# A change to a kernel

A Trainium2 kernel in Tile. Each change is traced through the code before it is run; then its result is given, and at the end why.

## The inputs

From the reference program:

~~~python
kernel_name = 'mk_macaron_d1_jaxref_r8_0ca6c4'
~~~

The reference program's inputs, by name, type and shape:

~~~text
L0_attn_x: float32 [8, 512, 128]
L0_attn_Wq: float32 [128, 128]
L0_attn_bq: float32 [128]
L0_attn_Wk: float32 [128, 128]
L0_attn_bk: float32 [128]
L0_attn_Wv: float32 [128, 128]
L0_attn_bv: float32 [128]
L0_attn_gamma: float32 [128]
L0_attn_beta: float32 [128]
L0_ffn_ln_gamma: float32 [128]
L0_ffn_ln_beta: float32 [128]
L0_ffn_router_w: float32 [8, 128]
L0_ffn_gate_up_w: float32 [8, 768, 128]
L0_ffn_down_w: float32 [8, 128, 384]
L0_ffn_shared_gate_up_w: float32 [256, 128]
L0_ffn_shared_down_w: float32 [128, 128]
~~~

## The kernel

This version passes the check below. Lines that stand in the diff are not repeated here, as marked.

~~~python
from contextlib import ExitStack
import concourse.bass as bass
import concourse.tile as tile
from concourse import mybir
from concourse.masks import make_identity
from concourse._compat import with_exitstack
F32 = mybir.dt.float32
F16 = mybir.dt.float16
U32 = mybir.dt.uint32
I32 = mybir.dt.int32
AF = mybir.ActivationFunctionType
ALU = mybir.AluOpType
AX = mybir.AxisListType
P = 128
H = 128
NB = 8
W = 4
NE = 8
NF = 3
FF = NF * P
EW = 3 * FF
TOPK = 32
EPS = 1e-5
NEG_SLOPE = 0.01
TINY = 2.0**-126
TAKEN = -3.0e38
NG = 2
GB = NB // NG
GW = GB * W
GT = GW * P
NT = 2 * GT // P + NE - 1
NTP = (NT + 3) // 4 * 4
# ... lines 33 to 39 stand in the diff
@with_exitstack
def kernel_body(
    ctx: ExitStack,
    tc: tile.TileContext,
    x: bass.AP,
    wqkvT: bass.AP,
    bqk: bass.AP,
    bv: bass.AP,
    attn_gamma: bass.AP,
    attn_beta: bass.AP,
    ffn_gb: bass.AP,
    router_wT: bass.AP,
    expert_w: bass.AP,
    sh_gate_upT: bass.AP,
    sh_downT: bass.AP,
    out: bass.AP,
):
    nc = tc.nc
    x_t = x.rearrange("b (w p) h -> b p w h", p=P)
    out_t = out.rearrange("b (w p) h -> b p w h", p=P)
    const = ctx.enter_context(tc.tile_pool(name="const", bufs=1))
    wts = ctx.enter_context(tc.tile_pool(name="wts", bufs=1))
    xpool = ctx.enter_context(tc.tile_pool(name="xpool", bufs=NB))
    grp = ctx.enter_context(tc.tile_pool(name="grp", bufs=2))
    one = ctx.enter_context(tc.tile_pool(name="one", bufs=1))
    front = ctx.enter_context(tc.tile_pool(name="front", bufs=GB))
    attn = ctx.enter_context(tc.tile_pool(name="attn", bufs=GB))
    work = ctx.enter_context(tc.tile_pool(name="work", bufs=2))
    small = ctx.enter_context(tc.tile_pool(name="small", bufs=2 * GB))
    hid = ctx.enter_context(tc.tile_pool(name="hid", bufs=3))
    gat = ctx.enter_context(tc.tile_pool(name="gat", bufs=4))
    ps_gu = ctx.enter_context(tc.tile_pool(name="ps_gu", bufs=3, space=bass.MemoryType.PSUM))
    ps_t = ctx.enter_context(tc.tile_pool(name="ps_t", bufs=1, space=bass.MemoryType.PSUM))
    ps_y = ctx.enter_context(tc.tile_pool(name="ps_y", bufs=1, space=bass.MemoryType.PSUM))
    ps_m = ctx.enter_context(tc.tile_pool(name="ps_m", bufs=3, space=bass.MemoryType.PSUM))
    dram = ctx.enter_context(tc.tile_pool(name="dram", bufs=1, space=bass.MemoryType.DRAM))
    xs = [xpool.tile([P, W, H], F32, tag="x", name=f"x_{b}") for b in range(NB)]
    for b in range(GB):
        nc.sync.dma_start(xs[b], x_t[b])
    gb = const.tile([P, 2], F32, tag="gb", name="gb")
    nc.sync.dma_start(gb, ffn_gb)
    rwT = const.tile([P, NE], F32, tag="rwT", name="rwT")
    nc.sync.dma_start(rwT, router_wT)
    gus = wts.tile([P, 2, P], F32, tag="gus", name="gu_sh")
# ... lines 84 to 89 stand in the diff
    bv_sb = const.tile([P, 1, H], F32, tag="bv", name="bv_sb")
# ... lines 91 to 98 stand in the diff
        nc.sync.dma_start(bqk_sb, bqk)
        nc.sync.dma_start(bv_sb[:, 0, :], bv.to_broadcast([P, H]))
        nc.sync.dma_start(ga_sb[:, 0, :], attn_gamma.to_broadcast([P, H]))
        nc.sync.dma_start(be_sb[:, 0, :], attn_beta.to_broadcast([P, H]))
    ident = const.tile([P, P], F32, tag="ident", name="ident")
    make_identity(nc, ident)
    mhalf = const.tile([P, GW], F32, tag="mhalf", name="mhalf")
    nc.gpsimd.memset(mhalf, -0.5)
    ones = const.tile([P, P], F32, tag="ones", name="ones")
    nc.gpsimd.memset(ones, 1.0)
    before = const.tile([P, P], F32, tag="before", name="before")
    nc.gpsimd.memset(before, 1.0)
    nc.gpsimd.affine_select(
        before, before, [[1, P]], ALU.is_gt, 0.0, base=0, channel_multiplier=-1
    )
    tri = const.tile([P, NE, NE], F32, tag="tri", name="tri")
    nc.gpsimd.memset(tri, 1.0)
    nc.gpsimd.affine_select(
        tri, tri, [[1, NE], [-1, NE]], ALU.is_ge, 0.0, base=0, channel_multiplier=0
    )
    zero = const.tile([1, H], F32, tag="zero", name="zero")
    nc.gpsimd.memset(zero, 0.0)
    def iota(name, shape, pattern, base=0, channel_multiplier=0, dtype=F32):
        t = const.tile(shape, dtype, tag=name, name=name)
        nc.gpsimd.iota(
            t, pattern, base=base, channel_multiplier=channel_multiplier,
            allow_small_or_imprecise_dtypes=True,
        )
        return t
    rev8 = iota("rev8", [P, 1, NE], [[0, 1], [-1, NE]], base=NE)
    lane = iota("lane", [P, 1, P], [[0, 1], [1, P]])
    tno = iota("tno", [P, 1, NTP], [[0, 1], [1, NTP]])
    fills = iota("fills", [P, 1, GW], [[0, 1], [P, GW]])
    toks = const.tile([P, 2, GW, 1], F16, tag="toks", name="toks")
    for k in range(2):
        sign = 1 - 2 * k
        nc.gpsimd.iota(
            toks[:, k], [[sign * P, GW], [0, 1]], base=sign, channel_multiplier=sign,
            allow_small_or_imprecise_dtypes=True,
        )
    spare = iota("spare", [P, NTP], [[P, NTP]], base=1 + 2 * GT, channel_multiplier=1)
    PAD = GW // 2
    csum = []
    for i in range(2):
        t = const.tile([P, PAD + GW, NE], F32, tag=f"cs{i}", name=f"csum_{i}")
        nc.gpsimd.memset(t[:, 0:PAD, :], 0.0)
        csum.append(t)
    def stats(src, name):
        st = small.tile([P, W, 6], F32, tag="st", name=f"st{name}")
        mv = small.tile([P, W, 2], F32, tag="mv", name=f"mv{name}")
        for w in range(W):
            nc.vector.bn_stats(st[:, w, :], src[:, w, :])
        for w in range(W):
            nc.vector.bn_aggr(mv[:, w, :], st[:, w, :])
        return mv
    def scales(mv, name, factor=1.0, eps=EPS):
        ve = small.tile([P, W], F32, tag="ve", name=f"ve{name}")
        nc.gpsimd.tensor_scalar(ve, mv[:, :, 1], factor, eps, ALU.mult, ALU.add)
        rstd = small.tile([P, W], F32, tag="rstd", name=f"rstd{name}")
        nc.gpsimd.tensor_tensor(rstd, ve, mhalf[:, 0:W], ALU.pow)
        return rstd
    def shifts(mv, rstd, name):
        nb = small.tile([P, W], F32, tag="nb", name=f"nb{name}")
        nc.vector.scalar_tensor_tensor(nb, mv[:, :, 0], -1.0, rstd, ALU.mult, ALU.mult)
        return nb
    def normalize(dst, src, mv, rstd):
        for w in range(W):
            nc.vector.tensor_scalar(
                dst[:, w, :], src[:, w, :], mv[:, w, 0:1], rstd[:, w : w + 1],
                ALU.subtract, ALU.mult,
            )
    def normalize_act(dst, src, rstd, nb):
        for w in range(W):
            nc.scalar.activation(
                dst[:, w, :], src[:, w, :], AF.Identity,
                bias=nb[:, w : w + 1], scale=rstd[:, w : w + 1],
            )
    def transposed(src, name, n=W):
        tp = ps_m.tile([P, W, P], F32, tag="m", name=name)
        for w in range(n):
            nc.tensor.transpose(tp[:, w, :], src[:, w, :], ident)
        return tp
    routed = {}
    class Routing:
        pass
    def begin(key, g):
        r = routed[key, g] = Routing()
        r.rows = dram.tile([1 + GT, H], F32, tag=f"n{key}{g}", name=f"rows_{key}_{g}")
        r.ys = dram.tile([1 + 2 * GT + NTP * P, H], F32, tag=f"y{key}{g}", name=f"ys_{key}_{g}")
# ... lines 188 to 194 stand in the diff
        nm = f"_{key}_{b}"
        mv = stats(xb, nm)
# ... lines 197 to 211 stand in the diff
        for w in range(W):
            nc.tensor.matmul(lg[:, w, 0:NE], nT[:, w, :], rwT, start=True, stop=True)
# ... lines 214 to 219 stand in the diff
        pg = ps_m.tile([P, W, P], F32, tag="m", name=f"pgs_{key}_{b}")
        nc.tensor.matmul(pg, gus[:, 0, :], nT, start=True, stop=True)
        yield 0.6
        s = work.tile([P, W, P], F32, tag="ss", name=f"ss_{key}_{b}")
        nc.scalar.activation(s, pg, AF.Silu)
        pu = ps_m.tile([P, W, P], F32, tag="m", name=f"pus_{key}_{b}")
        nc.tensor.matmul(pu, gus[:, 1, :], nT, start=True, stop=True)
        yield 0.6
        nc.vector.tensor_tensor(s, pu, s, ALU.mult)
        yield 0.7
        ysh = ps_m.tile([P, W, H], F32, tag="m", name=f"ysh_{key}_{b}")
        for w in range(W):
            nc.tensor.matmul(ysh[:, w, :], s[:, w, :], dns, start=True, stop=True)
        yield 0.6
        nc.vector.tensor_tensor(xb, ysh, xb, ALU.add)
        yield 0.7
    def route(key, g):
        r = routed[key, g]
        lgs = r.lgs
        full = [P, GW, NE]
        def big(tag):
            return one.tile(full, F32, tag=tag, name=f"{tag}_{key}_{g}")
        def col(tag):
            return one.tile([P, GW, 1], F32, tag=tag, name=f"{tag}_{key}_{g}")
        mx, sm, m0, m1, i0 = (col(t) for t in ("mx", "sm", "m0", "m1", "i0"))
        pr, eq, o0, o1 = (big(t) for t in ("pr", "eq", "o0", "o1"))
        nc.vector.tensor_reduce(mx[:, :, 0], lgs, AX.X, ALU.max)
        yield 0.32
        nc.vector.tensor_tensor(pr, lgs, mx.to_broadcast(full), ALU.subtract)
        yield 0.32
        nc.scalar.activation(pr, pr, AF.Exp)
        nc.vector.tensor_reduce(sm[:, :, 0], pr, AX.X, ALU.add)
        yield 0.32
        nc.vector.reciprocal(sm, sm)
        yield 0.32
        nc.vector.tensor_tensor(pr, pr, sm.to_broadcast(full), ALU.mult)
        yield 0.32
        nc.vector.scalar_tensor_tensor(pr, pr, TINY, pr, ALU.is_ge, ALU.mult)
        yield 0.32
        def first(o, m):
            nc.vector.tensor_reduce(m[:, :, 0], pr, AX.X, ALU.max)
            yield 0.32
            nc.vector.tensor_tensor(eq, pr, m.to_broadcast(full), ALU.is_equal)
            yield 0.32
            nc.vector.tensor_tensor(eq, eq, rev8.to_broadcast(full), ALU.mult)
            yield 0.32
            nc.vector.tensor_reduce(i0[:, :, 0], eq, AX.X, ALU.max)
            yield 0.32
            nc.vector.tensor_tensor(
                o, rev8.to_broadcast(full), i0.to_broadcast(full), ALU.is_equal
            )
            yield 0.32
        yield from first(o0, m0)
# ... lines 273 to 278 stand in the diff
        yield 0.32
        nc.vector.tensor_copy(a[:, PAD:, :], own)
        yield 0.32
        step = 1
        while step < GW:
            nc.vector.tensor_tensor(
                c[:, PAD:, :], a[:, PAD:, :], a[:, PAD - step : PAD + GW - step, :], ALU.add
            )
            yield 0.32
            a, c = c, a
            step *= 2
        yield 1.0
        rank = ps_m.tile([P, W, P], F32, tag="m", name=f"rank_{key}_{g}")
        rank = rank.rearrange("p a b -> p (a b)")[:, 0 : (GW + 1) * NE]
# ... lines 293 to 298 stand in the diff
        nc.vector.tensor_copy(cnt[:, :, 0], rank[:, GW, :])
        yield 0.2
        nc.vector.tensor_tensor(
            cmp, cnt.to_broadcast([P, NE, GW]), fills.to_broadcast([P, NE, GW]), ALU.is_gt
        )
        yield 0.32
        tiles = one.tile([P, 1, NE], F32, tag="tiles", name=f"tiles_{key}_{g}")
        nc.vector.tensor_reduce(tiles[:, 0, :], cmp, AX.X, ALU.add)
        yield 0.32
        upto = one.tile([P, NE, NE], F32, tag="upto", name=f"upto_{key}_{g}")
        nc.vector.tensor_tensor(upto, tri, tiles.to_broadcast([P, NE, NE]), ALU.mult)
        yield 0.32
        end = one.tile([P, 1, NE], F32, tag="end", name=f"end_{key}_{g}")
        nc.vector.tensor_reduce(end[:, 0, :], upto, AX.X, ALU.add)
        yield 0.32
        base = one.tile([P, 1, NE], F32, tag="base", name=f"base_{key}_{g}")
        nc.vector.tensor_tensor(base, end, tiles, ALU.subtract)
        yield 0.2
        nc.vector.tensor_scalar(base, base, float(P), None, ALU.mult)
        yield 0.2
        at = big("at")
        nc.vector.tensor_tensor(at, rank[:, 0:GW, :], base.to_broadcast(full), ALU.add)
        yield 0.2
        posf = one.tile([P, 2, GW], F32, tag="posf", name=f"posf_{key}_{g}")
        for k, o in ((0, o0), (1, o1)):
            nc.vector.tensor_tensor(eq, o, at, ALU.mult)
            yield 0.32
            nc.vector.tensor_reduce(posf[:, k, :], eq, AX.X, ALU.add)
            yield 0.32
        pos = one.tile([P, 2 * GW, 1], U32, tag="pos", name=f"pos_{key}_{g}")
        nc.vector.tensor_copy(pos[:, :, 0], posf.rearrange("p k w -> p (k w)"))
        yield 0.2
        lo = one.tile([P, 2 * GW, 1], U32, tag="lo", name=f"lo_{key}_{g}")
        nc.vector.tensor_scalar(lo, pos, P - 1, None, ALU.bitwise_and)
        yield 0.32
        hi = one.tile([P, 2 * GW, 1], U32, tag="hi", name=f"hi_{key}_{g}")
        nc.vector.tensor_scalar(hi, pos, 7, None, ALU.logical_shift_right)
        yield 0.32
        hot = one.tile([P, 2 * GW, NTP], F16, tag="hot", name=f"hot_{key}_{g}")
        nc.vector.tensor_tensor(
            hot, tno.to_broadcast([P, 2 * GW, NTP]), hi.to_broadcast([P, 2 * GW, NTP]),
            ALU.is_equal,
        )
        yield 1.5
        for k in range(2):
            h = hot[:, k * GW : (k + 1) * GW, :]
            nc.vector.tensor_tensor(h, h, toks[:, k].to_broadcast([P, GW, NTP]), ALU.mult)
            yield 0.8
        inv = ps_m.tile([P, W, P], F32, tag="m", name=f"inv_{key}_{g}")
        inv = inv.rearrange("p a b -> p (a b)")[:, 0:NTP]
        part, all_lanes = 8, []
        for q in range(0, 2 * GW, part):
            lanes = gat.tile([P, part, P], F16, tag="lanes", name=f"lanes_{key}_{g}_{q}")
            nc.vector.tensor_tensor(
                lanes, lane.to_broadcast([P, part, P]),
                lo[:, q : q + part, :].to_broadcast([P, part, P]), ALU.is_equal,
            )
            all_lanes.append(lanes)
            yield 1.2
        yield 1.0
        for q, lanes in zip(range(0, 2 * GW, part), all_lanes):
            for j in range(part):
                i = q + j
                nc.tensor.matmul(
                    inv, lanes[:, j, :], hot[:, i, :], start=(i == 0), stop=(i == 2 * GW - 1)
                )
        r.src = grp.tile([P, NTP], U32, tag="src", name=f"src_{key}_{g}")
        signed = one.tile([P, NTP], F32, tag="signed", name=f"signed_{key}_{g}")
        nc.vector.tensor_copy(signed, inv)
        yield 0.2
        nc.vector.scalar_tensor_tensor(r.src, signed, -1.0, signed, ALU.mult, ALU.max)
        yield 0.2
        whose = one.tile([P, NTP, NE], F32, tag="whose", name=f"whose_{key}_{g}")
        nc.vector.tensor_tensor(
            whose, end.to_broadcast([P, NTP, NE]),
            tno.rearrange("p o t -> p t o").to_broadcast([P, NTP, NE]), ALU.is_le,
        )
        yield 0.5
        ex = one.tile([P, NTP], F32, tag="ex", name=f"ex_{key}_{g}")
        nc.vector.tensor_reduce(ex, whose, AX.X, ALU.add)
        yield 0.5
        r.off = grp.tile([P, NTP], I32, tag="off", name=f"off_{key}_{g}")
        nc.vector.tensor_scalar(r.off, ex, float(NE - 1), float(EW), ALU.min, ALU.mult)
        yield 0.32
        second = one.tile([P, NTP], F32, tag="second", name=f"second_{key}_{g}")
        nc.vector.tensor_scalar(second, signed, 0.0, float(GT), ALU.is_lt, ALU.mult)
        yield 0.2
        r.dst = grp.tile([P, NTP], U32, tag="dst", name=f"dst_{key}_{g}")
        nc.vector.tensor_tensor(second, second, r.src, ALU.add)
        yield 0.2
        nobody = one.tile([P, NTP], F32, tag="nobody", name=f"nobody_{key}_{g}")
        nc.vector.scalar_tensor_tensor(nobody, signed, 0.0, spare, ALU.is_equal, ALU.mult)
# ... lines 391 to 415 stand in the diff
                self.got[c][:, j, :], None, self.r.rows,
# ... lines 417 to 438 stand in the diff
            pu = ps_gu.tile([P, FF], F32, tag="gu", name=f"pu_{self.nm}_{t}")
            nc.tensor.matmul(pu, xT, ew[:, bass.ds(o + FF, FF)], start=True, stop=True)
            s = hid.tile([P, NF, P], F32, tag="s", name=f"s_{self.nm}_{t}")
            nc.scalar.activation(s.rearrange("p f t -> p (f t)"), pg, AF.Silu)
            self.hs[t], self.ps[t] = s, pu
        def mult(self, t):
            sf = self.hs[t].rearrange("p f t -> p (f t)")
            nc.vector.tensor_tensor(sf, self.ps.pop(t), sf, ALU.mult)
        def flip(self, t):
            s = self.hs[t]
            tp = ps_t.tile([P, NF, P], F32, tag="t", name=f"hTp_{self.nm}_{t}")
            for f in range(NF):
                nc.tensor.transpose(tp[:, f, :], s[:, f, :], ident)
            hT = hid.tile([P, NF, P], F32, tag="hT", name=f"hT_{self.nm}_{t}")
            nc.scalar.copy(hT, tp)
# ... lines 454 to 460 stand in the diff
                nc.tensor.matmul(
# ... lines 462 to 487 stand in the diff
    def combine(key, b):
        g, i = divmod(b, GB)
        r = routed[key, g]
        xb = xs[b]
        yg = r.yg[b]
        for w in range(W):
            for k in range(2):
                q = i * W + w
                nc.vector.scalar_tensor_tensor(
                    xb[:, w, :], yg[:, k, w, :], r.gates[:, k, q : q + 1], xb[:, w, :],
                    ALU.mult, ALU.add,
                )
            if w % 2:
                yield 1.4
    def attention(b):
        xb = xs[b]
        h = attn.tile([P, W, H], F32, tag="h", name=f"ha_{b}")
        mv = stats(xb, f"_a_{b}")
        yield 1.3
        rstd = scales(mv, f"_a_{b}")
        yield 0.2
        normalize_act(h, xb, rstd, shifts(mv, rstd, f"_a_{b}"))
        nc.gpsimd.tensor_tensor(xb, xb, be_sb.to_broadcast([P, W, H]), ALU.add)
        yield 0.5
        tp = transposed(h, f"hTp_{b}")
        yield 0.3
        hT = attn.tile([P, W, P], F32, tag="a0", name=f"haT_{b}")
        nc.scalar.copy(hT, tp)
        yield 0.3
        qkT, pqk = [], []
        for i, s in enumerate("qk"):
            pq = ps_m.tile([P, W, P], F32, tag="m", name=f"p{s}_{b}")
            nc.tensor.matmul(pq, wqkv[:, i, :], hT, start=True, stop=True)
            yield 0.4
            t = attn.tile([P, W, P], F32, tag=f"a{i + 1}", name=f"{s}T_{b}")
            nc.scalar.activation(t, pq, AF.Identity, bias=bqk_sb[:, i : i + 1])
            qkT.append(t)
        pv = ps_m.tile([P, W, H], F32, tag="m", name=f"pv_{b}")
        for w in range(W):
            nc.tensor.matmul(pv[:, w, :], hT[:, w, :], wqkv[:, 2, :], start=True, stop=True)
# ... lines 528 to 537 stand in the diff
        tk = attn.tile([P, W, P], F32, tag="a0", name=f"tk_{b}")
        src = sc
        for r in range(TOPK // 8):
            m8 = small.tile([P, W, 8], F32, tag="am8", name=f"am8_{b}_{r}")
            for w in range(W):
                nc.vector.max(m8[:, w, :], src[:, w, :])
            if r == 0:
                nm = small.tile([P, W], F32, tag="nm", name=f"nm_{b}")
                nc.vector.tensor_scalar(nm, m8[:, :, 0], -1.0, None, ALU.mult)
            yield 0.9
            for w in range(W):
                nc.vector.match_replace(tk[:, w, :], m8[:, w, :], src[:, w, :], TAKEN)
            src = tk
            yield 1.1
            if r == 0:
                for w in range(W):
                    nc.scalar.activation(
                        sc[:, w, :], sc[:, w, :], AF.Exp, bias=nm[:, w : w + 1]
# ... lines 556 to 566 stand in the diff
        po = ps_m.tile([P, W, H], F32, tag="m", name=f"po_{b}")
        for w in range(W):
            nc.tensor.matmul(po[:, w, :], pT[:, w, :], v[:, w, :], start=True, stop=True)
        yield 0.4
        o = attn.tile([P, W, H], F32, tag="a2", name=f"o_{b}")
        for w in range(W):
            nc.scalar.activation(o[:, w, :], po[:, w, :], AF.Copy, scale=rs[:, w, :])
        yield 0.4
        nc.vector.scalar_tensor_tensor(o, o, NEG_SLOPE, o, ALU.mult, ALU.max)
        yield 0.7
        nc.gpsimd.tensor_tensor(o, o, h, ALU.add)
        yield 0.3
        mv = stats(o, f"_o_{b}")
        yield 1.3
        rstd = scales(mv, f"_o_{b}")
        yield 0.2
        normalize_act(o, o, rstd, shifts(mv, rstd, f"_o_{b}"))
        yield 0.4
        nc.gpsimd.tensor_tensor(o, o, ga_sb.to_broadcast([P, W, H]), ALU.mult)
        yield 0.3
        nc.vector.tensor_tensor(xb, xb, o, ALU.add)
        yield 0.7
    def chain(*gens):
        for g in gens:
            yield from g
    def together(gens, lag=0, least=0.0):
        live, n = dict(enumerate(gens)), 0
        while live:
            spent = 0.0
            for i in list(live):
                if n >= i * lag:
                    try:
                        cost = next(live[i])
                    except StopIteration:
                        del live[i]
                        continue
                    spent += cost
                    yield cost
            n += 1
            if live and spent < least:
                yield least - spent
    class Beside:
        def __init__(self):
            self.gens, self.credit = [], 0.0
        def add(self, gen):
            self.gens.append(gen)
        def step(self):
            while self.gens:
                try:
                    return next(self.gens[0])
                except StopIteration:
                    self.gens.pop(0)
            return None
        def spend(self, us):
            self.credit += us
            while self.credit > 0:
                cost = self.step()
                if cost is None:
                    self.credit = 0.0
                    return
                self.credit -= cost
        def drain(self, until=lambda: False):
            while not until() and self.step() is not None:
                pass
            self.credit = 0.0
    def blocks(g):
        return range(g * GB, (g + 1) * GB)
    beside = Beside()
    def attend(g):
# ... lines 636 to 642 stand in the diff
        yield from route(1, g)
# ... lines 644 to 746 stand in the diff
    from concourse.bass_utils import run_bass_kernel_spmd
    a = {k: np.asarray(v) for k, v in inputs.items()}
    down = a["L0_ffn_down_w"].transpose(0, 2, 1).reshape(NE, NF, P, H).transpose(0, 2, 1, 3)
    arrays = {
        "x": a["L0_attn_x"],
        "wqkvT": np.stack([a["L0_attn_Wq"].T, a["L0_attn_Wk"].T, a["L0_attn_Wv"].T]),
        "bqk": np.stack([a["L0_attn_bq"], a["L0_attn_bk"]], axis=1),
        "bv": a["L0_attn_bv"][None],
        "attn_gamma": a["L0_attn_gamma"][None],
        "attn_beta": a["L0_attn_beta"][None],
        "ffn_gb": np.stack([a["L0_ffn_ln_gamma"], a["L0_ffn_ln_beta"]], axis=1),
        "router_wT": a["L0_ffn_router_w"].T,
        "expert_w": np.concatenate(
            [a["L0_ffn_gate_up_w"].transpose(0, 2, 1), down.reshape(NE, P, NF * H)], axis=2
        ),
        "sh_gate_upT": a["L0_ffn_shared_gate_up_w"].T,
        "sh_downT": a["L0_ffn_shared_down_w"].T,
    }
    arrays = {f"in_{k}": np.ascontiguousarray(v) for k, v in arrays.items()}
    nc = bacc.Bacc("TRN2", target_bir_lowering=False, num_devices=1)
    args = [
        nc.dram_tensor(k, v.shape, mybir.dt.from_np(v.dtype), kind="ExternalInput").ap()
        for k, v in arrays.items()
    ]
    out = nc.dram_tensor("out_x", a["L0_attn_x"].shape, F32, kind="ExternalOutput").ap()
    with tile.TileContext(nc) as tc:
        kernel_body(tc, *args, out)
    r = run_bass_kernel_spmd(nc, [arrays], core_ids=[0])
    return r.results[0]["out_x"]
~~~

## The check

Each version is built for the chip and then run in the instruction-level simulator with its race detector on. The run must end, and the outputs must be finite and agree with the reference within bounds. A version can fail by a data race, a semaphore race, a deadlock, NaN or inf, wrong values, a read of memory that it has not written, or a refusal by the build. The simulator fills memory that was never written with NaN and refuses most reads of bytes that still belong to an earlier tile. Tile gives a tile its slot at its first write; tiles of one tag take their slots in the order in which the code first writes them, while other ready work may be reordered; a deadlock over slots is found when the kernel is built.

## Change 1, to the kernel above

~~~diff
--- before.py
+++ after.py
@@ -33,7 +33,8 @@
 CH = 4
 LAG = 4
 LEAST = 1.5
-HEAD = 0.3
+HEAD = 1.5
+LANDING = 12.0
 AHEAD = 12
 LAST = 5
 BUDGET = (2.5, 4.2, 4.2, 2.5)
@@ -84,6 +85,8 @@
     nc.sync.dma_start(gus, sh_gate_upT.rearrange("h (c f) -> h c f", f=P))
     dns = wts.tile([P, H], F32, tag="dns", name="dn_sh")
     nc.sync.dma_start(dns, sh_downT)
+    for b in range(GB, NB):
+        nc.sync.dma_start(xs[b], x_t[b])
     ew = wts.tile([P, NE * EW], F32, tag="ew", name="ew")
     wqkv = const.tile([P, 3, H], F32, tag="wqkv", name="wqkv")
     bqk_sb = const.tile([P, 2], F32, tag="bqk", name="bqk_sb")
@@ -91,8 +94,6 @@
     ga_sb = const.tile([P, 1, H], F32, tag="ga", name="ga_sb")
     be_sb = const.tile([P, 1, H], F32, tag="be", name="be_sb")
     def load_rest():
-        for b in range(GB, NB):
-            nc.sync.dma_start(xs[b], x_t[b])
         for e in range(NE):
             nc.sync.dma_start(ew[:, e * EW : (e + 1) * EW], expert_w[e])
         nc.sync.dma_start(wqkv, wqkvT.rearrange("t h o -> h t o"))
@@ -188,7 +189,7 @@
         nc.sync.dma_start(r.rows[0:1, :], zero)
         r.lgs = grp.tile([P, GW, NE], F32, tag="lgs", name=f"lgs_{key}_{g}")
         r.nT, r.yg = {}, {}
-    def norm(key, b):
+    def norm(key, b, on_act=True):
         g, i = divmod(b, GB)
         r = routed[key, g]
         xb = xs[b]
@@ -197,15 +198,17 @@
         yield 1.3
         rstd = scales(mv, nm, 1.0 + EPS, EPS * EPS)
         yield 0.2
-        nb = shifts(mv, rstd, nm)
         n = front.tile([P, W, H], F32, tag="n1", name=f"n1_{key}_{b}")
-        normalize_act(n, xb, rstd, nb)
+        if on_act:
+            normalize_act(n, xb, rstd, shifts(mv, rstd, nm))
+        else:
+            normalize(n, xb, mv, rstd)
         rows_t = r.rows[1 : 1 + GT, :].rearrange("(b w p) h -> b p w h", p=P, w=W)
         nc.sync.dma_start(rows_t[i], n)
-        yield 1.0
+        yield 1.6
         tp = transposed(n, f"nTp_{key}_{b}")
         yield 0.2
-        nT = r.nT[b] = front.tile([P, W, P], F32, tag="nT", name=f"nT_{key}_{b}")
+        nT = r.nT[b] = front.tile([P, W, P], F32, tag="nT", bufs=2 * GB, name=f"nT_{key}_{b}")
         nc.scalar.activation(nT, tp, AF.Identity, bias=gb[:, 1:2], scale=gb[:, 0:1])
         yield 0.2
         lg = ps_m.tile([P, W, P], F32, tag="m", name=f"lg_{key}_{b}")
@@ -214,6 +217,30 @@
         yield 0.4
         nc.vector.tensor_copy(r.lgs[:, i * W : (i + 1) * W, :], lg[:, :, 0:NE])
         yield 0.3
+    def shared_early(key, b):
+        g = b // GB
+        xb, nT = xs[b], routed[key, g].nT[b]
+        pg = ps_m.tile([P, W, P], F32, tag="m", name=f"pgs_{key}_{b}")
+        nc.tensor.matmul(pg, gus[:, 0, :], nT, start=True, stop=True)
+        yield 0.6
+        s = work.tile([P, W, P], F32, tag="ss", name=f"ss_{key}_{b}")
+        nc.scalar.activation(s, pg, AF.Silu)
+        pu = ps_m.tile([P, W, P], F32, tag="m", name=f"pus_{key}_{b}")
+        nc.tensor.matmul(pu, gus[:, 1, :], nT, start=True, stop=True)
+        yield 0.6
+        u = work.tile([P, W, P], F32, tag="us", name=f"us_{key}_{b}")
+        nc.scalar.copy(u, pu)
+        yield 0.6
+        nc.gpsimd.tensor_tensor(s, u, s, ALU.mult)
+        yield 0.6
+        ysh = ps_m.tile([P, W, H], F32, tag="m", name=f"ysh_{key}_{b}")
+        for w in range(W):
+            nc.tensor.matmul(ysh[:, w, :], s[:, w, :], dns, start=True, stop=True)
+        yield 0.6
+        nc.scalar.copy(u, ysh)
+        yield 0.6
+        nc.gpsimd.tensor_tensor(xb, u, xb, ALU.add)
+        yield 0.6
     def shared(key, b):
         g = b // GB
         xb, nT = xs[b], routed[key, g].nT[b]
@@ -273,6 +300,10 @@
         nc.vector.scalar_tensor_tensor(pr, o0, -4.0, pr, ALU.mult, ALU.add)
         yield 0.32
         yield from first(o1, m1)
+        th = col("th")
+        r.gates = grp.tile([P, 2, GW], F32, tag="gates", name=f"gates_{key}_{g}")
+        nc.vector.tensor_tensor(th, m0, m1, ALU.subtract)
+        yield 0.2
         a, c = csum
         own = big("own")
         nc.vector.tensor_tensor(own, o0, o1, ALU.add)
@@ -293,6 +324,7 @@
         rank = rank.rearrange("p (w e) -> p w e", e=NE)
         nc.tensor.matmul(rank, ones, a[:, PAD - 1 :, :], start=True, stop=False)
         nc.tensor.matmul(rank[:, 0:GW, :], before, own, start=False, stop=True)
+        nc.scalar.activation(th, th, AF.Tanh, scale=0.5)
         yield 1.5
         cmp = one.tile([P, NE, GW], F32, tag="cmp", name=f"cmp_{key}_{g}")
         cnt = one.tile([P, NE, 1], F32, tag="cnt", name=f"cnt_{key}_{g}")
@@ -391,25 +423,26 @@
         yield 0.2
         nc.vector.tensor_tensor(r.dst, second, nobody, ALU.add)
         yield 0.2
-        th = col("th")
-        nc.vector.tensor_tensor(th, m0, m1, ALU.subtract)
-        yield 0.32
-        nc.scalar.activation(th, th, AF.Tanh, scale=0.5)
-        r.gates = grp.tile([P, 2, GW], F32, tag="gates", name=f"gates_{key}_{g}")
         nc.vector.tensor_scalar(r.gates[:, 0, :], th[:, :, 0], 0.25, 0.25, ALU.mult, ALU.add)
-        yield 0.32
+        yield 0.2
         nc.vector.tensor_scalar(r.gates[:, 1, :], th[:, :, 0], -0.25, 0.25, ALU.mult, ALU.add)
-        yield 0.32
+        yield 0.2
     last_put = []
     apart = const.tile([1, 1], F32, tag="apart", name="apart")
     class Experts:
         def __init__(self, key, g):
             self.r, self.nm = routed[key, g], f"{key}_{g}"
-            self.got, self.offs, self.hs, self.ps, self.ys = {}, {}, {}, {}, {}
+            self.got, self.offs, self.hs, self.ps = {}, {}, {}, {}
+            self.ys, self.yb = {}, {}
             self.group = f"ys_{key}_{g}"
+            sizes = [1, 1, 2] if (key, g) == (0, 0) else [CH]
+            while sum(sizes) < NT:
+                sizes.append(min(CH, NT - sum(sizes)))
+            self.chunks = [(sum(sizes[:c]), n) for c, n in enumerate(sizes)]
+            self.where = [(c, j) for c, n in enumerate(sizes) for j in range(n)]
         def fetch(self, t):
             last_put.clear()
-            c, j = divmod(t, CH)
+            c, j = self.where[t]
             if j == 0:
                 self.got[c] = gat.tile([P, CH, H], F32, tag="xg", name=f"xg_{self.nm}_{c}")
             nc.gpsimd.indirect_dma_start(
@@ -417,22 +450,23 @@
                 bass.IndirectOffsetOnAxis(ap=self.r.src[:, t : t + 1], axis=0),
             )
         def turn(self, c):
-            n = min(CH, NT - c * CH)
+            t0, n = self.chunks[c]
             tp = transposed(self.got[c], f"xTp_{self.nm}_{c}", n)
-            xT = gat.tile([P, CH, P], F32, tag="xT", name=f"xT_{self.nm}_{c}")
+            xT = gat.tile([P, CH, P], F32, tag="xT", bufs=3, name=f"xT_{self.nm}_{c}")
             nc.scalar.activation(
                 xT[:, 0:n, :], tp[:, 0:n, :], AF.Identity, bias=gb[:, 1:2], scale=gb[:, 0:1]
             )
             _, vals = nc.values_load_multi_w_load_instructions(
-                self.r.off[0:1, c * CH : c * CH + CH], engines=[mybir.EngineType.PE],
+                self.r.off[0:1, t0 : t0 + n], engines=[mybir.EngineType.PE],
                 min_val=0, max_val=(NE - 1) * EW,
                 skip_runtime_bounds_check_because="clamped to the last expert's offset",
             )
             for j in range(n):
-                self.offs[c * CH + j] = vals[j]
+                self.offs[t0 + j] = vals[j]
             self.got[c] = xT
         def up(self, t):
-            xT = self.got[t // CH][:, t % CH, :]
+            c, j = self.where[t]
+            xT = self.got[c][:, j, :]
             o = self.offs[t]
             pg = ps_gu.tile([P, FF], F32, tag="gu", name=f"pg_{self.nm}_{t}")
             nc.tensor.matmul(pg, xT, ew[:, bass.ds(o, FF)], start=True, stop=True)
@@ -454,7 +488,7 @@
             self.hs[t] = hT
         def down(self, t):
             hT, o = self.hs.pop(t), self.offs[t]
-            c, j = divmod(t, CH)
+            c, j = self.where[t]
             if j == 0:
                 self.ys[c] = ps_y.tile([P, CH, H], F32, tag="y", name=f"y_{self.nm}_{c}")
             for f in range(NF):
@@ -462,26 +496,36 @@
                     self.ys[c][:, j, :], hT[:, f, :], ew[:, bass.ds(o + 2 * FF + f * H, H)],
                     start=(f == 0), stop=(f == NF - 1),
                 )
-        def bring(self, c):
-            n = min(CH, NT - c * CH)
-            yb = gat.tile([P, CH, H], F32, tag="yb", name=f"yb_{self.nm}_{c}")
-            nc.scalar.copy(yb[:, 0:n, :], self.ys[c][:, 0:n, :])
-            self.ys[c] = yb
+        def bring(self, t):
+            c, j = self.where[t]
+            n = self.chunks[c][1]
+            if c == len(self.chunks) - 1:
+                a, b = j, j + 1
+            elif j == n - 1:
+                a, b = 0, n
+            else:
+                return []
+            if a == 0:
+                self.yb[c] = gat.tile(
+                    [P, CH, H], F32, tag="yb", bufs=3, name=f"yb_{self.nm}_{c}"
+                )
+            nc.scalar.copy(self.yb[c][:, a:b, :], self.ys[c][:, a:b, :])
+            return range(t - (b - a) + 1, t + 1)
         def put(self, t):
-            c, j = divmod(t, CH)
+            c, j = self.where[t]
             if last_put:
                 nc.gpsimd.memset(apart, 0.0)
             last_put.append(t)
             put = nc.gpsimd.indirect_dma_start(
                 self.r.ys, bass.IndirectOffsetOnAxis(ap=self.r.dst[:, t : t + 1], axis=0),
-                self.ys[c][:, j, :], None,
+                self.yb[c][:, j, :], None,
             ).ins
             tc.declare_no_dep(put, group=self.group, reason="rows of other tokens")
             tc.add_to_no_dep_group(self.group, put)
     def load(key, b):
         g, i = divmod(b, GB)
         r = routed[key, g]
-        yg = r.yg[b] = gat.tile([P, 2, W, H], F32, tag="yg", name=f"yg_{key}_{b}")
+        yg = r.yg[b] = gat.tile([P, 2, W, H], F32, tag="yg", bufs=3, name=f"yg_{key}_{b}")
         ys_t = r.ys[1 : 1 + 2 * GT, :].rearrange("(k b w p) h -> b k p w h", k=2, p=P, w=W)
         for k in range(2):
             nc.sync.dma_start(yg[:, k], ys_t[i, k])
@@ -528,10 +572,11 @@
         yield 0.4
         v = attn.tile([P, W, H], F32, tag="v", name=f"v_{b}")
         nc.vector.tensor_tensor(v, pv, bv_sb.to_broadcast([P, W, H]), ALU.add)
+        yield 0.7
         psc = ps_m.tile([P, W, P], F32, tag="m", name=f"psc_{b}")
         for w in range(W):
             nc.tensor.matmul(psc[:, w, :], qkT[0][:, w, :], qkT[1][:, w, :], start=True, stop=True)
-        yield 0.7
+        yield 0.4
         sc = attn.tile([P, W, P], F32, tag="sc", name=f"sc_{b}")
         nc.scalar.activation(sc, psc, AF.Copy, scale=float(H) ** -0.5)
         yield 0.3
@@ -556,11 +601,12 @@
                     )
         nc.vector.scalar_tensor_tensor(sc, tk, TAKEN, sc, ALU.is_equal, ALU.mult)
         yield 0.7
-        tp = transposed(sc, f"pTp_{b}")
         rs = small.tile([P, W, 1], F32, tag="rs", name=f"rs_{b}")
         nc.vector.tensor_reduce(rs[:, :, 0], sc, AX.X, ALU.add)
         nc.vector.reciprocal(rs, rs)
         yield 0.9
+        tp = transposed(sc, f"pTp_{b}")
+        yield 0.3
         pT = attn.tile([P, W, P], F32, tag="a1", name=f"pT_{b}")
         nc.scalar.copy(pT, tp)
         yield 0.3
@@ -636,7 +682,7 @@
         for b in blocks(g):
             load(0, b)
         begin(1, g)
-        yield 9.0
+        yield LANDING
         yield from together(
             (chain(combine(0, b), attention(b), norm(1, b)) for b in blocks(g)), LAG, LEAST
         )
@@ -644,103 +690,117 @@
     def finish(g):
         for b in blocks(g):
             load(1, b)
-        yield 6.0
+        yield LANDING
         for b in blocks(g):
             yield from combine(1, b)
             nc.sync.dma_start(out_t[b], xs[b])
+    def finish_last(g):
+        for b in blocks(g):
+            load(1, b)
+        r = routed[1, g]
+        for b in blocks(g):
+            xb, yg = xs[b], r.yg[b]
+            for w in range(W):
+                q = b % GB * W + w
+                nc.scalar.activation(
+                    yg[:, 1, w, :], yg[:, 1, w, :], AF.Copy, scale=r.gates[:, 1, q : q + 1]
+                )
+                nc.vector.scalar_tensor_tensor(
+                    xb[:, w, :], yg[:, 0, w, :], r.gates[:, 0, q : q + 1], xb[:, w, :],
+                    ALU.mult, ALU.add,
+                )
+            nc.gpsimd.tensor_tensor(xb, xb, yg[:, 1], ALU.add)
+            nc.sync.dma_start(out_t[b], xb)
+    fetchable = set()
     def ready(gen, stage):
         yield from gen
         fetchable.add(stage)
-    tc_guard = tc.manual_schedule()
-    with tc_guard:
-        for g in range(NG):
-            begin(0, g)
-        first = Beside()
-        first.add(together(norm(0, b) for b in blocks(0)))
-        first.drain()
-        load_rest()
-        fetchable = set()
-        nc.gpsimd.tensor_scalar(dns, dns, 0.5, None, ALU.mult)
-        other = Beside()
-        other.add(together((chain(shared(0, b), norm(0, b + GB)) for b in blocks(0)), 1))
-        other.add(together((shared(0, b) for b in blocks(1)), 1))
-        for cost in ready(route(0, 0), 0):
-            other.spend(cost * HEAD)
+    def rounds(gens, n):
+        for _ in range(n):
+            for g in gens:
+                next(g, None)
+    def stream():
         stages = [(0, 0), (0, 1), (1, 0), (1, 1)]
-        ex = []
         tiles = [(s, t) for s in range(len(stages)) for t in range(NT)]
-        asked = 0
-        def ask(n, upto):
-            nonlocal asked
-            while n and asked < min(upto, len(tiles)) and tiles[asked][0] in fetchable:
-                s, t = tiles[asked]
-                if s == len(ex):
-                    ex.append(Experts(*stages[s]))
-                ex[s].fetch(t)
-                asked += 1
-                n -= 1
-        def chunk_of(i):
-            s, t = tiles[i]
-            return s, t // CH
-        turned = set()
-        def turn(i):
-            if i < len(tiles) and chunk_of(i) not in turned:
-                s, c = chunk_of(i)
-                last = s * NT + min(NT, (c + 1) * CH)
-                if last <= asked:
-                    turned.add((s, c))
-                    ex[s].turn(c)
-        puts, brings = [], []
-        def put(n):
-            while n and puts:
-                s, t = puts.pop(0)
-                ex[s].put(t)
-                n -= 1
-        ask(AHEAD, AHEAD)
-        beside.gens = other.gens
-        beside.add(ready(route(0, 1), 1))
+        ex, turned, puts, asked = [], set(), [], 0
         for i in range(len(tiles) + 2):
             s, t = tiles[min(i, len(tiles) - 1)]
+            closing = t >= NT - 6
             if i < len(tiles):
                 if t == NT - LAST and s + 1 < len(stages):
                     beside.drain(lambda: s + 1 in fetchable)
-                ask(2, i + AHEAD)
+                n = AHEAD if i == 0 else 2
+                upto = i + (5 if closing else AHEAD)
+                while n and asked < min(upto, len(tiles)) and tiles[asked][0] in fetchable:
+                    u, v = tiles[asked]
+                    if u == len(ex):
+                        ex.append(Experts(*stages[u]))
+                    ex[u].fetch(v)
+                    asked += 1
+                    n -= 1
+            def turn(i):
+                if i < asked:
+                    u, v = tiles[i]
+                    c = ex[u].where[v][0]
+                    if (u, c) not in turned and u * NT + sum(ex[u].chunks[c]) <= asked:
+                        turned.add((u, c))
+                        ex[u].turn(c)
+            def put(n):
+                while n and puts:
+                    u, v = puts.pop(0)
+                    ex[u].put(v)
+                    n -= 1
+            if i < len(tiles):
                 turn(i)
                 ex[s].up(t)
-            budget = BUDGET[s]
-            for j in brings:
-                ex[j[0]].bring(j[1])
-            brings = []
-            beside.spend(budget / 2)
+            if 3 <= i:
+                u, v = tiles[i - 3]
+                puts += [(u, k) for k in ex[u].bring(v)]
+            beside.spend(BUDGET[s] / 2)
             if i < len(tiles):
                 ex[s].mult(t)
                 turn(i + 2)
             if 1 <= i <= len(tiles):
                 u, v = tiles[i - 1]
                 ex[u].flip(v)
-            put(1 if len(puts) <= CH else 2)
-            beside.spend(budget / 2)
+            put(2 if closing or len(puts) > CH else 1)
+            beside.spend(BUDGET[s] / 2)
             if 2 <= i:
                 u, v = tiles[i - 2]
                 ex[u].down(v)
-                if v % CH == CH - 1 or v == NT - 1:
-                    c = v // CH
-                    if v == NT - 1:
-                        put(-1)
-                        ex[u].bring(c)
-                        for k in range(c * CH, NT):
-                            ex[u].put(k)
-                        if u == 0 or u == 1:
-                            beside.add(ready(attend(u), u + 2))
-                            beside.add(together((shared(1, b) for b in blocks(u)), 1))
-                        if u == 2:
-                            beside.add(finish(0))
-                    else:
-                        brings.append((u, c))
-                        puts += [(u, k) for k in range(c * CH, (c + 1) * CH)]
+            if 3 <= i and tiles[i - 3][1] == NT - 1:
+                u = tiles[i - 3][0]
+                put(-1)
+                if u < 2:
+                    beside.add(ready(attend(u), u + 2))
+                    beside.add(together((shared(1, b) for b in blocks(u)), 1))
+                if u == 2:
+                    beside.add(finish(0))
+        u, v = tiles[-1]
+        puts += [(u, k) for k in ex[u].bring(v)]
+        put(-1)
+    with tc.manual_schedule():
+        for g in range(NG):
+            begin(0, g)
+        now = [norm(0, b, b % 2 == 1) for b in blocks(0)]
+        soon = [norm(0, b) for b in blocks(1)]
+        rounds(now, 3)
+        rounds(soon, 1)
+        nc.gpsimd.tensor_scalar(dns, dns, 0.5, None, ALU.mult)
+        rounds(now, 1)
+        rounds(now, 1)
+        rounds(soon, 1)
+        load_rest()
+        rounds(now, 3)
+        beside.add(together(soon))
+        beside.add(together((shared_early(0, b) for b in blocks(0)), 2))
+        for cost in ready(route(0, 0), 0):
+            beside.spend(cost * HEAD)
+        beside.add(together((shared(0, b) for b in blocks(1)), 1))
+        beside.add(ready(route(0, 1), 1))
+        stream()
         beside.drain()
-        for _ in finish(1):
-            pass
+        finish_last(1)
 def kernel(**inputs):
     import numpy as np
     import concourse.bacc as bacc
~~~

### Trace

1. Hunks in order:
- Constants: HEAD 0.3 to 1.5, new LANDING 12.0.
- Loads of `xs[4..7]` leave `load_rest` and are issued earlier on the sync queue.
- `norm` gains `on_act`; tag "nT" goes to 8 slots.
- New `shared_early`: tags "m", "ss", new "us".
- `th` and `r.gates` move up in `route`.
- `Experts` gets `chunks` and `where`, with sizes [1,1,2,4,...] for stage (0,0). xT, yb and yg drop to 3 slots; `bring` works per tile.
- `attention` moves yields and a transpose.
- LANDING replaces the fixed yields; `finish_last` is new.
- The driver becomes `rounds`, `stream` and a new opening.

2. SBUF space, per partition. xs 16384, ew 36864, gus and dns 1536, gat 8192+8192+6144+6144+12288 = 40960, front 8192+16384 = 24576, attn six tags x 8192 = 49152, work 8192, hid 9216. Together: 186880. Const comes to 8096, small 416x8 = 3328, grp 1120x2 = 2240, one 9344. The total is 209888 bytes against about 208 KiB, so about 2,900 remain. PSUM tags are unchanged: 3+1+1+3 = 8 banks. Space closes.

3. Opening rounds. `norm` has seven yields: stats, scales, n1 write, tp, nT, lg, lgs copy. `now` gets 3+1+1+3 = 8 steps, which ends it; `soon` gets 2 and continues in `together(soon)` at its n1 write. By then blocks 0-3 have had their n1 rows transposed and stored, so the four n1 slots can free. small holds 8 mv tiles, exactly 4+4. The early x loads precede the stats of blocks 4-7. `normalize` takes fp32 [P,1] scalars, as the DVE allows.

4. Is a tile written before its slot's earlier reader is emitted? tp for four blocks is emitted with three "m" slots; the fourth waits on PE for ACT's nT copy, emitted next round. The old `together(norm...)` has the same order and built. PE waits for ACT, and that ACT copy needs only the first tp. No cycle.

5. xg slots: NT = 39, and stage 0 chunks are {0},{1},{2,3},{4..7},{8..11},... At i = 0, `n = AHEAD` fetches tiles 0..11: five chunks in four slots. fetch(8) waits on gpsimd until chunk 0 is transposed. `turn(0)` follows directly; it needs got[0], off and work emitted before fetch(8), nothing behind it on gpsimd. It is a wait between engines like step 4's, not a ring.

6. yg: four `load` calls into three slots. The fourth load's first sync DMA waits for the first block's combine, whose data comes from a DMA already issued. Behind it on sync stand the `begin` zero row and rows/out stores, which that combine does not need. `finish_last` is alike: block 4's gpsimd add frees a slot.

7. Does every `up(t)` find its chunk turned? At i=0, turn(0) does chunk 0 and turn(2) chunk 2; i=1 does chunk 1; i=2 does chunk 3. Three xT slots: chunk 3 takes chunk 0's, last read by up(0). At a stage boundary with late fetchability: asked 39, then 40, 41, 42, 43 at i=35..38 and 45 at i=39. Chunk 0 of stage 1 needs 43, so turn(40) at i=38 passes. The last chunk loads off[36:39], three values for n=3.

8. bring and put. bring(i-3) follows down of that tile, done in the previous iteration. A middle chunk copies 0:n at j=n-1 and returns its n tiles. The last chunk copies j:j+1 per tile, and returns one. For i = 157, bring(154) and down(155); after the loop bring(155) and put(-1). The ACT read of column j and the next PE write share a bank, and Tile orders same-bank pairs. Outstanding puts stay near four or five, inside three yb slots. In `beside`, attend(u) is added after put(-1), so its loads follow all scatters.

9. `shared_early`: gpsimd reads only u, s and xb, all SBUF; PSUM is read by ACT copies. With lag 2, block 2's ss is written at n=5, after block 0's ysh matmul at n=4. Block 2's us comes at n=6, after block 0's add in the same round. dns is halved before, once. The values equal `shared`.

10. nT lifetime: eight slots hold key 0; norm(1,0..3) reuses slots read by `shared_early`, and norm(1,4..7) those read by `shared(0,4..7)`, all emitted earlier. Gates: th is written by DVE, Tanh follows, then the two affine writes before any combine. The grp slot from two routes back is spent.

11. Can a "m" shortage close a ring through in-order queues? One way would be three unread "m" tiles when a new one is written, with its consumer ahead of the old readers.
- Attention unread steps are 6, 8, 9, 10, 12, 24, 26, 38, 40; with lag 4, two coincide at most (12 and 8, 10 and 6, 24 and 12, 38 and 26). A turn makes three.
- lg4..lg7 against rank: beside reaches the last lgs copy at cost 10.8, while rank comes after 8.56 x 1.5 = 12.8. The copies are emitted first.
- `shared_early` has at most two unread, plus rank: three.

12. `shared(0, blocks 1)` with lag 1 has three unread tiles at costs 4.3, 6.2 and 7.5. route(0,0) spends 26.08 x 1.5 = 39.1 against 27.6 of work, so beside is empty at the start of the stream. Half budgets of 1.25 stop at 1.8, 3.1, 4.3, 5.6, 6.9, 8.2. The stop at 4.3 meets turn(3), already done; the one at 8.2 meets turn(3) again. turn(4) falls at 6.9 with two unread. No ring here. The later `shared(1, b)` alignments are not counted to the end; that is the remaining doubt.

13. `finish_last`: ACT scales yg[:,1] in place with a [P,1] scale, DVE adds gate 0 times yg[:,0], gpsimd adds yg[:,1], then the store. The sum is `combine`'s. Shared adds were drained before. The attention edits move yields and put the pT transpose after the row sums; both read the same sc.

14. Weighing: no certain fault appears. The riskiest new access is fetch(8) into a fifth xg chunk, closed by `turn(i)` needing nothing behind it on gpsimd. Slot deadlock is the residual risk. The forecast is a pass.

Verdict before the run: it passes the check (chance of passing: 75 in 100).

### Result

The version passed the check.

## Why change 1 passed

A near version deadlocked:

~~~text
DeadlockException: Deadlock detected!
Tile ss_0_2_531 (needed by I-532, InstActivation from kernel.py::227) is waiting for a slot of tag 'ss' of pool 'work' (bufs=2); all of that tag's slots are held by ss_0_0_506, ss_0_1_518.
Tile ysh_0_0_541 (needed by I-542, InstMatmult from kernel.py::238) is waiting for a slot of tag 'm' of pool 'ps_m' (bufs=3); all of that tag's slots are held by pgs_0_2_522, pgs_0_3_537, pus_0_2_533.
If the tiles on a line above must be live at the same time, raise bufs= for their tag or give some of them another tag.
  line 832, in kernel: with tile.TileContext(nc) as tc:
~~~

From that version to this one:

~~~diff
--- before.py
+++ after.py
@@ -794,5 +794,5 @@
         rounds(now, 3)
         beside.add(together(soon))
-        beside.add(together((shared_early(0, b) for b in blocks(0)), 1))
+        beside.add(together((shared_early(0, b) for b in blocks(0)), 2))
         for cost in ready(route(0, 0), 0):
             beside.spend(cost * HEAD)
~~~

The place easiest to break is the new `shared_early`, which puts four blocks through two "ss" slots and three "m" slots. The gpsimd product takes a step of its own, so `ss` is written at a block's second step and last read by the `ysh` matmuls at its fifth.

With lag 1, block 2 reaches its Silu in round 3, while block 0 issues `ysh` only in round 4. By then `pgs_0_2`, `pus_0_2` and `pgs_0_3` fill tag "m". The message prints this ring: `ss_0_2_531` waits for a slot held by `ss_0_0_506`, whose last reader is the `ysh_0_0` matmul. `ysh_0_0_541` waits on `pgs_0_2_522` and the two others, and `pgs_0_2` is freed only by the Silu that writes `ss_0_2`.

With `for b in blocks(0)), 2))`, block 2 starts in round 4, after block 0's `ysh` in that round, and writes `ss_0_2` in round 5. When `ysh_0_0` needs a slot, `pgs_0_0`, `pus_0_0` and `pgs_0_1` have all had their reads issued, the last in round 3. `us_0_2` comes in round 6, just after block 0's add. At most two "m" tiles of `shared_early` are unread, three with `rank`.

The deciding rule comes from the check and the message: same-tag tiles take slots in code order, and a slot frees only after its readers. A build deadlock gives no program, so nothing reaches a chip.

The trace in hindsight. The forecast was right. Step 9 decided it: block 2's `ss` at n=5 after block 0's `ysh` at n=4, and its `us` at n=6 after the add. Step 11 added the matching count of at most two unread "m" tiles. The recounts agree: 209888 bytes, route cost 26.08, beside work 27.6, 8.56 before `rank`, and stops at 1.8 to 8.2. Step 12 left the later `shared(1, b)` alignments uncounted; the pass settles that they build without a slot deadlock. The pass settles the slot order of step 11's attention steps too. Timing and behaviour on a chip: not run.

To carry over. When staggered generators share tags, lay out by round each tile's first write and last read for the given lag. Check that no write needing a reused slot precedes the reader that frees it while its own inputs hold the slots which that reader needs.
